# PSUM bank assignment and PE/DVE ordering in the closing steps of the chunked LSTM: last-row logits, row sums and gates

A Trainium2 kernel in raw Bass, reviewed for correctness before it was run.

## The reference

~~~python
import numpy as np
import jax
import jax.numpy as jnp
def _softmax(x, axis=-1):
    return jax.nn.softmax(x, axis=axis)
def _gelu(x):
    return jax.nn.gelu(x, approximate=True)
def _silu(x):
    return jax.nn.silu(x)
def _sigmoid(x):
    return jax.nn.sigmoid(x)
def _layernorm(x, axis=-1, eps=1e-05):
    m = jnp.mean(x, axis=axis, keepdims=True)
    v = jnp.var(x, axis=axis, keepdims=True)
    return (x - m) / jnp.sqrt(v + eps)
def _scatter_add(tgt, idx, src, axis=0):
    return tgt.at[idx].add(src)
def _segment_sum(src, seg, n):
    return jax.ops.segment_sum(src, seg, n)
kernel_name = 'mk_adj_ffn_d1_adj_r2_f2d2fd'
def setup_inputs(seed: int=0):
    np.random.seed(seed)
    _w = jnp.asarray
    def _rec_inputs():
        import jax
        import jax.numpy as jnp
        _gk = jax.random.key(seed)
        x = -8.776e-05 + 1 * jax.random.normal(jax.random.fold_in(_gk, 1), (10000, 128), jnp.float32)
        _w = (1.0 + jnp.arange(10000, dtype=jnp.float32)) ** (-0.5)
        _w = _w / _w.mean()
        _pij = jnp.clip(0.0016 * _w[:, None] * _w[None, :], 0.0, 1.0)
        _a = jax.random.uniform(jax.random.fold_in(_gk, 2), (10000, 10000)) < _pij
        _a = jnp.logical_or(_a, jnp.eye(10000, dtype=bool))
        _af = _a.astype(jnp.float32)
        _af = _af * jax.random.uniform(jax.random.fold_in(_gk, 3), (10000, 10000), jnp.float32, 0.05, 1)
        adj = _af
        return (x, adj)
    x, adj = _rec_inputs()
    def _L0_gnn_setup():
        import jax, jax.numpy as jnp
        import numpy as np
        N_USER = 10000
        N_ITEM = 10000
        HID = 128
        key = jax.random.key(seed)
        k1, k2, k3, k4, k5, k6, k7 = jax.random.split(key, 7)
        scale = 1.0 / np.sqrt(HID)
        return {'user_feat': jax.random.normal(k1, (N_USER, HID), dtype=jnp.float32), 'item_feat': jax.random.normal(k2, (N_ITEM, HID), dtype=jnp.float32), 'adj': jax.random.uniform(k3, (N_USER, N_ITEM), dtype=jnp.float32), 'W_item': jax.random.uniform(k4, (HID, HID), dtype=jnp.float32, minval=-scale, maxval=scale), 'b_item': jax.random.uniform(k5, (HID,), dtype=jnp.float32, minval=-scale, maxval=scale), 'W_user': jax.random.uniform(k6, (HID, HID), dtype=jnp.float32, minval=-scale, maxval=scale), 'b_user': jax.random.uniform(k7, (HID,), dtype=jnp.float32, minval=-scale, maxval=scale)}
    _L0_gnn_all = _L0_gnn_setup()
    _L0_gnn_in = {k: v for k, v in _L0_gnn_all.items() if k in ('item_feat', 'W_item', 'b_item', 'W_user', 'b_user')}
    del _L0_gnn_all
    def _L0_ffn_setup():
        import jax, jax.numpy as jnp
        import numpy as np
        B, T, D, H, L = (16, 2048, 128, 128, 2)
        def _lstm(x, W_ih, W_hh, b_ih, b_hh):
            x_proj = jnp.einsum('btd,gd->btg', x, W_ih) + b_ih + b_hh
            h0 = jnp.zeros((x.shape[0], W_hh.shape[1]), x.dtype)
            c0 = jnp.zeros_like(h0)
            def step(carry, xp):
                h, c = carry
                gates = xp + h @ W_hh.T
                i, f, g, o = jnp.split(gates, 4, axis=-1)
                c = jax.nn.sigmoid(f) * c + jax.nn.sigmoid(i) * jnp.tanh(g)
                h = jax.nn.sigmoid(o) * jnp.tanh(c)
                return ((h, c), h)
            _, hs = jax.lax.scan(step, (h0, c0), jnp.swapaxes(x_proj, 0, 1))
            return jnp.swapaxes(hs, 0, 1)
        key = jax.random.key(seed)
        ks = jax.random.split(key, 9)
        s = 1.0 / np.sqrt(H)
        u = lambda k, shape: jax.random.uniform(k, shape, jnp.float32, -s, s)
        return {'x': jax.random.normal(ks[0], (B, T, D), jnp.float32), 'W_ih': u(ks[1], (4 * H, D)), 'W_hh': u(ks[2], (4 * H, H)), 'b_ih': u(ks[3], (4 * H,)), 'b_hh': u(ks[4], (4 * H,)), 'W_lin': u(ks[5], (L, H)), 'b_lin': u(ks[6], (L,)), 'fw_att': jnp.full((1, H), 0.001, jnp.float32), 'bw_att': jnp.full((1, H), 0.001, jnp.float32)}
    _L0_ffn_all = _L0_ffn_setup()
    _L0_ffn_in = {k: v for k, v in _L0_ffn_all.items() if k in ('W_ih', 'W_hh', 'b_ih', 'b_hh', 'W_lin', 'b_lin', 'fw_att', 'bw_att')}
    del _L0_ffn_all
    return {'x': x, 'adj': adj, 'L0_gnn_item_feat': _L0_gnn_in['item_feat'], 'L0_gnn_W_item': _L0_gnn_in['W_item'], 'L0_gnn_b_item': _L0_gnn_in['b_item'], 'L0_gnn_W_user': _L0_gnn_in['W_user'], 'L0_gnn_b_user': _L0_gnn_in['b_user'], 'L0_ffn_W_ih': _L0_ffn_in['W_ih'], 'L0_ffn_W_hh': _L0_ffn_in['W_hh'], 'L0_ffn_b_ih': _L0_ffn_in['b_ih'], 'L0_ffn_b_hh': _L0_ffn_in['b_hh'], 'L0_ffn_W_lin': _L0_ffn_in['W_lin'], 'L0_ffn_b_lin': _L0_ffn_in['b_lin'], 'L0_ffn_fw_att': _L0_ffn_in['fw_att'], 'L0_ffn_bw_att': _L0_ffn_in['bw_att']}
def reference(x, adj, L0_gnn_item_feat, L0_gnn_W_item, L0_gnn_b_item, L0_gnn_W_user, L0_gnn_b_user, L0_ffn_W_ih, L0_ffn_W_hh, L0_ffn_b_ih, L0_ffn_b_hh, L0_ffn_W_lin, L0_ffn_b_lin, L0_ffn_fw_att, L0_ffn_bw_att):
    import jax
    import jax.numpy as jnp
    def _L0_gnn_ref(user_feat, item_feat, adj, W_item, b_item, W_user, b_user):
        import jax, jax.numpy as jnp
        import numpy as np
        N_USER = 10000
        N_ITEM = 10000
        HID = 128
        h = item_feat @ W_item.T + b_item
        b = user_feat @ W_user.T + b_user
        return jax.nn.relu(adj @ h + b)
    def _L0_ffn_ref(x, W_ih, W_hh, b_ih, b_hh, W_lin, b_lin, fw_att, bw_att):
        import jax, jax.numpy as jnp
        import numpy as np
        B, T, D, H, L = (16, 2048, 128, 128, 2)
        def _lstm(x, W_ih, W_hh, b_ih, b_hh):
            x_proj = jnp.einsum('btd,gd->btg', x, W_ih) + b_ih + b_hh
            h0 = jnp.zeros((x.shape[0], W_hh.shape[1]), x.dtype)
            c0 = jnp.zeros_like(h0)
            def step(carry, xp):
                h, c = carry
                gates = xp + h @ W_hh.T
                i, f, g, o = jnp.split(gates, 4, axis=-1)
                c = jax.nn.sigmoid(f) * c + jax.nn.sigmoid(i) * jnp.tanh(g)
                h = jax.nn.sigmoid(o) * jnp.tanh(c)
                return ((h, c), h)
            _, hs = jax.lax.scan(step, (h0, c0), jnp.swapaxes(x_proj, 0, 1))
            return jnp.swapaxes(hs, 0, 1)
        lstm_out = _lstm(x, W_ih, W_hh, b_ih, b_hh)
        logits = jnp.einsum('bth,lh->btl', lstm_out, W_lin) + b_lin
        g = jax.lax.stop_gradient(jnp.argmax(logits, axis=-1).astype(lstm_out.dtype))[..., None]
        w = g * lstm_out
        inc = jnp.cumsum(w, axis=1)
        prefix = inc - w
        suffix = inc[:, -1:, :] - inc
        return 2.0 * lstm_out + prefix * fw_att + suffix * bw_att
    x = x + _L0_gnn_ref(_layernorm(x, axis=-1), L0_gnn_item_feat, adj, L0_gnn_W_item, L0_gnn_b_item, L0_gnn_W_user, L0_gnn_b_user)
    x = x + _L0_ffn_ref(_layernorm(x, axis=-1)[None], L0_ffn_W_ih, L0_ffn_W_hh, L0_ffn_b_ih, L0_ffn_b_hh, L0_ffn_W_lin, L0_ffn_b_lin, L0_ffn_fw_att, L0_ffn_bw_att)[0]
    return x
_drawn_inputs = setup_inputs
def setup_inputs(seed=0):
    import zlib
    import numpy as np
    out = dict(_drawn_inputs(seed))
    spreads = {'L0_ffn_fw_att': (0.0010000000474974513, 0.6),
     'L0_ffn_bw_att': (0.0010000000474974513, 0.6)}
    factors = {}
    for name, (base, spread) in spreads.items():
        noise = np.random.default_rng([zlib.crc32(name.encode()), seed]).standard_normal(out[name].shape)
        drawn = base * np.exp(spread * noise) if base else spread * noise
        out[name] = jnp.asarray(drawn.astype(out[name].dtype))
    for name, factor in factors.items():
        out[name] = (out[name] * factor).astype(out[name].dtype)
    return out
~~~

## The kernel before

This version failed with a data race:

~~~text
PsumBankConflict: PSUM bank conflict (core 0): PE WRITE(psZ) and the earlier DVE READ(psZ) both use PSUM bank 7, partitions 0-31, and nothing orders them: the earlier instruction is DVE instruction #1987 and engine PE is only synchronized with DVE instructions through #1986. Two engines may not access one 2048-byte PSUM bank within the same 32-partition quadrant at the same time, reads included and whether or not their bytes overlap (here partitions 0-127 on DVE and 0-127 on PE): the bank is one single-ported RAM per partition and the hardware does not arbitrate. On trn2 the NEFF runs to completion and NRT reports TRAINIUM_NC_ERROR_TYPE_PSUM_COLLISION (NRT_EXEC_COMPLETED_WITH_ERR, code 1004), a colliding read can return corrupted data and a colliding Activation or DVE write is mostly dropped; measured for every pairing of a PE write, an Activation read or write and a DVE read or write in one block, clean across quadrants and across banks. Order the two with a semaphore wait, or put them on different banks. (neuron-cc's scheduler fences such pairs, in a pass concourse does not run; Tile serializes the accesses to each PSUM bank.)
[cut]
~~~

Parts that the change does not touch are left out, as marked.

~~~python
from contextlib import ExitStack
import concourse.bass as bass
from concourse import mybir
P = 128
N = 10000
HID = 128
NB = 20
BW = N // NB
CH = N // P
TAIL = N - CH * P
PIECES = 20
SIZES = [CH // PIECES + (r < CH % PIECES) for r in range(PIECES)]
STARTS = [sum(SIZES[:r]) for r in range(PIECES)]
MAXC = max(SIZES)
RAW = 4
CUT = 4
HALF = 2
HALVES = 2 * PIECES
LAST = PIECES - 1
assert PIECES % RAW == 0 and HALVES % CUT == 0 and SIZES[LAST] < MAXC == 2 * HALF
SUB = 4
SW = BW // SUB
QUADS = (CH + 1 + 3) // 4
AHEAD = 3
PARTS = (0, 1, 4, 8, 12, 16, QUADS)
EPS = 1e-5
K = 250
L = N // K
W = L
STEPS = W + L
KG = K // 2
HL = L // 2
PAIRS = L // 2
SLOTS = K + 1
WHOLE = BW // L
assert BW - WHOLE * L == HL
OUTS = 25
OW = N // OUTS
HANDOVER_TOL = 2.0 ** -19
assert K * L == N and OW % L == 0 and L % 8 == 0 and OW >= 3 * L
Z_BANK = (0, 2)
T_BANK = (4, 5)
D_BANK = (6, 7)
SUM_BANK, TOT_BANK = 0, 1
SHIFT_BANK, OK_BANK = 4, 2
CHECK_AFTER = 15
AT = dict(relu=1, x1=2, bias=2, rows2=3, stats2=4, pair2=5, eps2=6, scale2=7, norm2=8, back2=9, out2=10,
          rows1=12, stats1=13, pair1=14, eps1=15, scale1=16, norm1=17, back1=18, out1=19,
          store=9, load=11, wx=10)
def program(nc, xT, itemT, adj_main, adj_tail, w_itemT, b_item, w_userT, b_user, w_ihT, w_hhT,
            b_ih, b_hh, w_linT, b_lin, fw, bw, out):
    f32 = mybir.dt.float32
    f32r = mybir.dt.float32r
    i32 = mybir.dt.int32
    ALU = mybir.AluOpType
    ACT = mybir.ActivationFunctionType
    ds = bass.ds
    x1_dram = nc.dram_tensor("x1_copy", (P, N), f32).ap()
    ctx = ExitStack()
    with ctx:
        def sb(name, shape, dt=f32, where=ctx):
            return where.enter_context(nc.sbuf_tensor(name, shape, dt))
        def pb(name, shape, where=ctx):
            return where.enter_context(nc.psum_tensor(name, shape, f32))
        def sem(name):
            return ctx.enter_context(nc.semaphore(name))
        u = sb("u", [P, L * SLOTS])
        centre = sb("centre", [P, P])
        ident = sb("ident", [P, P])
        ones = sb("ones", [P, P])
        minus_half = sb("minus_half", [P, 1])
        inv_rows = sb("inv_rows", [2, P])
        wi = sb("wi", [P, HID])
        wu = sb("wu", [P, HID])
        bi = sb("bi", [P, HID])
        bu = sb("bu", [P, 1])
        wx = sb("wx", [P, 4 * HID])
        wh = sb("wh", [P, 4 * HID])
        wl = sb("wl", [P, 2])
        bl = sb("bl", [P, 2])
        wdc = sb("wdc", [P, 1])
        thr0 = sb("thr0", [P, 1])
        thr = sb("thr", [P, 1])
        fwc = sb("fwc", [P, 1])
        bwc = sb("bwc", [P, 1])
        hfw = sb("hfw", [P, 1])
        dfb = sb("dfb", [P, 1])
        mbw = sb("mbw", [P, 1])
        okmin = sb("okmin", [P, 1])
        flag = sb("flag", [P, 1], i32)
        total = sb("total", [P, 1])
        first = ExitStack()
        item_hi = sb("item_hi", [P, (CH + 1) * HID], f32r, first)
        item_lo = sb("item_lo", [P, (CH + 1) * HID], f32r, first)
# ... lines 95 to 119 left out
        y = sb("y", [P, N])
        hist = sb("hist", [P, L, K])
        C = sb("C", [P, K])
        go = sb("go", [P, 2, 2 * KG])
# ... lines 124 to 127 left out
        wd = sb("wd", [P, HID])
        gh = sb("gh", [P, 2, 2, K])
        mgh = sb("mgh", [P, 2, 2, K])
        run = sb("run", [P, 2, 2, K])
# ... lines 132 to 150 left out
        g_cum = sb("g_cum", [P, BW + 1])
        psZ = pb("psZ", [P, 8, 512])
        wi_in = sem("wi_in")
        w_in = sem("w_in")
# ... lines 155 to 202 left out
        d_ready = sem("d_ready")
        gated = sem("gated")
        run_ready = sem("run_ready")
        run_reset = sem("run_reset")
# ... lines 207 to 240 left out
        def cols(c0, n=1):
            return slice(c0 * BW, (c0 + n) * BW)
        def half_cols(r, h):
            n = HALF if h == 0 else SIZES[r] - HALF + (r == LAST)
            return n * BW, h * HALF * BW
        def by_pool(f):
            return f % 3 == 2
        def chunks_of(t, a, b):
            return t[:, a * L:b * L].rearrange("p (k l) -> p k l", l=L)
        def last_row(l):
            return x1[:, :].rearrange("p (k l) -> p k l", l=L)[:, :, l]
        def shift_of(a, b, t=None):
            return (shift if t is None else t)[:, a:b].unsqueeze(2).to_broadcast([P, b - a, L])
        def by_step(l0, l1, s0, s1):
            return u[:, :].rearrange("p (l s) -> p l s", s=SLOTS)[:, l0:l1, s0:s1]
        def zb(g, bank):
            return psZ[:, Z_BANK[g] + bank, 0:2 * KG]
        def tb(g, j, n=1):
            return psZ[:, T_BANK[g], j * KG:(j + n) * KG]
        def group(t, g):
            return t[:, g * KG:(g + 1) * KG]
        block = ctx.enter_context(nc.Block())
        @block.sync
        def _(sp):
# ... lines 265 to 268 left out
            load_items(1)
            def load_block(j, wait=True, move=True, prefetch=True, items={}):
                for r in range(PIECES):
                    if wait or r >= RAW:
# ... lines 273 to 312 left out
        def _(pool):
            pool.memset(ident[:, :], 0.0).then_inc(const_ready, 1)
            pool.memset(centre[:, :], -1.0 / HID).then_inc(const_ready, 1)
            pool.memset(ones[:, :], 1.0).then_inc(const_ready, 1)
            pool.memset(minus_half[:, :], -0.5).then_inc(const_ready, 1)
            pool.memset(inv_rows[:, :], 1.0 / HID).then_inc(const_ready, 1)
            pool.wait_ge(const_ready, 5)
            for m, d in ((ident, 1.0), (centre, 1.0 - 1.0 / HID)):
                pool.affine_select(out=m[:, :], in_=m[:, :], compare_op=ALU.not_equal, fill=d,
                                   base=0, pattern=[[-1, P]], channel_multiplier=1)\
# ... lines 323 to 345 left out
            pool.wait_ge(h_ready[1], W)
            pool.tensor_copy(cap_h[:, 2:K - 1], hist[:, L - 1, 3:K]).then_inc(cap_h_ready, 1)
            pool.wait_ge(run_ready, 1)
            pool.wait_ge(head_x, 3)
            def steps_of(t, i):
                return t[:, ds(2 * i, 2), :]
            def write_y(i, par):
                pool.wait_ge(run_c_ready, i + 1)
# ... lines 354 to 356 left out
            def sums(i, par, reset=False):
                pool.wait_ge(gated, i + 1)
                if reset:
                    pool.memset(run[:, par, 0, 0:3:2], 0.0).then_inc(run_reset, 1)
                    pool.wait_ge(run_reset, 1)
                pool.tensor_tensor(run[:, par, 1, :], run[:, par, 0, :], gh[:, par, 0, :], ALU.add)\
                    .then_inc(run_ready, 1)
                pool.wait_ge(run_ready, 2 * i + 2)
                if not (isinstance(i, int) and i == 0):
                    pool.wait_ge(run_c_ready, i)
                pool.tensor_tensor(run[:, 1 - par, 0, :], run[:, par, 1, :], gh[:, par, 1, :], ALU.add)\
                    .then_inc(run_ready, 1)
                if not (isinstance(i, int) and i == 0):
                    write_y(i - 1, 1 - par)
                rows = x1[:, :].rearrange("p (k l) -> p l k", l=L)[:, ds(2 * i, 2), :]
                pool.tensor_tensor(base[:, :, :], hist[:, ds(2 * i, 2), :], rows, ALU.add).then_inc(base_ready, 1)
                pool.wait_ge(base_ready, i + 1)
                pool.wait_ge(mgh_ready, i + 1)
# ... lines 375 to 378 left out
            sums(1, 1)
            with nc.gpsimd.Fori(1, PAIRS // 4) as i:
                sums(2 * i, 0)
                sums(2 * i + 1, 1)
            pool.wait_ge(h_ready[0], W + HL)
            pool.tensor_copy(cap_h[:, 1:2], hist[:, HL - 1, 0:1]).then_inc(cap_h_ready, 1)
            pool.tensor_copy(cap_h[:, 0:1], hist[:, HL - 1, 2:3]).then_inc(cap_h_ready, 1)
            sums(PAIRS // 2, 0, reset=True)
            sums(PAIRS // 2 + 1, 1)
            with nc.gpsimd.Fori(PAIRS // 4 + 1, PAIRS // 2 - 1) as i:
                sums(2 * i, 0)
                sums(2 * i + 1, 1)
            sums(PAIRS - 2, 0)
            pool.wait_ge(run_c_ready, PAIRS - 1)
            write_y(PAIRS - 2, 0)
            pool.wait_ge(y_ready, PAIRS - 1)
            pool.wait_ge(last_rows, 2)
            pool.wait_ge(shift_sb_ready, 1)
# ... lines 397 to 402 left out
        def _(act):
# ... lines 404 to 421 left out
            def normalise(m):
                act.wait_ge(ln_scale, m + 1)
                for s in range(SUB):
                    last = nc.scalar.activation(normed[0:SW, s * HID:(s + 1) * HID], psT[0:SW, s * HID:(s + 1) * HID],
                                                ACT.Identity, bias=shift_rows[:, s:s + 1], scale=rstd[:, s:s + 1])
                last.then_inc(ln_normed, 1)
            def out_v(m):
                act.wait_ge(ln_back, m + 1)
                nc.scalar.activation(v[:, :], psV[:, 0:BW], ACT.Copy).then_inc(v_ready, 1)
            def out_u(m, odd, pair):
# ... lines 432 to 435 left out
                nc.scalar.activation(steps[:, ds(first + 2 * BW // L * pair, WHOLE), :],
                                     psV[:, a:b].rearrange("p (s l) -> p s l", l=L), ACT.Copy, bias=1.0)
                half, a = (slice(HL, L), 0) if odd else (slice(0, HL), WHOLE * L)
                nc.scalar.activation(steps[:, ds(1 + WHOLE + 2 * BW // L * pair, 1), half],
                                     psV[:, a:a + HL].unsqueeze(1), ACT.Copy, bias=1.0).then_inc(u_ready, 1)
            def split_hi(j, r, h, wait=True):
                s = 2 * r + h
                n, at = half_cols(r, h)
                per_block = PIECES // RAW + (r % RAW == LAST % RAW)
                arrived = 16 * (per_block * j + r // RAW + 1 + (r == LAST))
                if h == 0:
                    act.wait_ge(raw_in[r % RAW], arrived)
                if wait or s >= CUT:
                    act.wait_ge(halves_done, HALVES * j + (s - CUT + 1))
                nc.scalar.activation(a_hi[:, s % CUT, 0:n], raw[:, r % RAW, at:at + n], ACT.Copy)\
                    .then_inc(hi_ready, 1)
            def body(j, wait=True, has2=True, has1=True, items=False, odd=0, pair=0):
                for r in range(PIECES):
                    split_hi(j, r, 0, wait)
# ... lines 455 to 476 left out
            normalise(0)
            body(0, wait=False, has2=False, items=True)
            with nc.scalar.Fori(0, NB // 2 - 1) as i:
                body(2 * i + 1, odd=0, pair=i)
# ... lines 481 to 493 left out
            def scale_gated(i, par):
                act.wait_ge(gated, i + 1)
                if not (isinstance(i, int) and i < 2):
                    act.wait_ge(own_ready, i - 1)
                nc.scalar.activation(mgh[:, par, :, :], gh[:, par, :, :], ACT.Copy, scale=mbw[:, 0:1])\
                    .then_inc(mgh_ready, 1)
            def scale_run(i, par):
# ... lines 501 to 523 left out
            lstm_pair(1, 1)
            with nc.scalar.Fori(1, PAIRS // 2 - 1) as i:
                lstm_pair(2 * i, 0)
                lstm_pair(2 * i + 1, 1)
            lstm(STEPS - 1, lambda: scale_gated(PAIRS - 2, 0))
            scale_run(PAIRS - 2, 0)
            act.wait_ge(total_ready, 1)
            nc.scalar.activation(shift[:, :], cum[:, 0:K], ACT.Identity, scale=dfb[:, 0:1], bias=total[:, 0:1])\
# ... lines 532 to 534 left out
            with act.If(redo > 0):
                with nc.scalar.Fori(0, N) as t:
                    act.wait_ge(g_z, t + 1)
                    nc.scalar.activation(g_gt[:, :], psZ[:, 0, 0:4], ACT.Tanh).then_inc(g_t, 1)
                    act.wait_ge(g_c, t + 1)
                    nc.scalar.activation(g_tanh[:, :], g_C[:, :], ACT.Tanh, scale=0.5).then_inc(g_th, 1)
# ... lines 541 to 545 left out
        def _(pe):
            def to_rows(m, par):
                if not (isinstance(m, int) and m == 0):
                    pe.wait_ge(ln_normed, m)
                for s in range(SUB):
                    last = pe.transpose(psT[0:SW, s * HID:(s + 1) * HID], xb[:, par, s * SW:(s + 1) * SW], ident[:, :])
                last.then_inc(ln_rows, 1)
            def to_columns(m, reader=None, count=0):
                pe.wait_ge(ln_normed, m + 1)
                if reader is not None:
                    pe.wait_ge(reader, count)
                for s in range(SUB):
                    last = pe.transpose(psV[:, s * SW:(s + 1) * SW], normed[0:SW, s * HID:(s + 1) * HID],
                                        ident[0:SW, 0:SW])
                last.then_inc(ln_back, 1)
            def body(j, par, has2=True, has1=True, items=False):
                bank = psG[:, par, 0:BW]
                for r in range(PIECES):
# ... lines 564 to 567 left out
                    for h in range(2):
                        s = 2 * r + h
                        pe.wait_ge(lo_ready, HALVES * j + s + 1)
                        for i in range(half_cols(r, h)[0] // BW):
# ... lines 572 to 578 left out
                            pe.matmul(bank, w_hi, lo, start=False, stop=False)
                            last = pe.matmul(bank, w_lo, hi, start=False, stop=(c == CH))
                        last.then_inc(halves_done, 1)
                    if items and r == 0:
                        to_columns(0)
                    if items and r == AT["wx"]:
                        pe.wait_ge(wx_in, 48)
                        pe.matmul(psW[:, :], centre[:, :], wx[:, :], start=True, stop=False)
                        pe.matmul(psW[:, :], inv_rows[:, :], bb, start=False, stop=True).then_inc(wx_psum, 1)
                    if items and r == AT["bias"]:
                        pe.wait_ge(w_in, 16 * 7)
# ... lines 590 to 605 left out
            def item_quad(q):
# ... lines 607 to 612 left out
                for c in range(4 * q, min(4 * q + 4, CH + 1)):
                    rows = P if c < CH else TAIL
                    last = pe.matmul(psI[0:rows, q % 2, (c % 4) * HID:(c % 4 + 1) * HID],
                                     u[:, L + c * P:L + c * P + rows], wi[:, :], start=True, stop=True)
                last.then_inc(item_psum, 1)
            pe.wait_ge(const_ready, 7)
            item_quad(0)
# ... lines 620 to 622 left out
            item_quad(2)
            body(0, 0, has2=False, items=True)
            with nc.tensor.Fori(0, NB // 2 - 1) as i:
                body(2 * i + 1, 1)
# ... lines 627 to 630 left out
            to_columns(2 * NB - 1, u_ready, NB - 1)
            def from_input(n, g, row, late=0, wait=True, alone=False):
                cols_in = u[:, ds(row * SLOTS + late + g * KG, KG)]
                for bank in range(2):
                    if wait:
                        pe.wait_ge((t0_ready, t1_ready)[bank][g], n)
                    for j in range(2):
                        q = 2 * bank + j
                        last = pe.matmul(zb(g, bank)[:, j * KG:(j + 1) * KG], wx[:, q * HID:(q + 1) * HID], cols_in,
                                         start=(j == 0), stop=alone, skip_group_check=True)
                    if alone:
                        last.then_inc((z0_ready, z1_ready)[bank][g], 1)
            def from_state(n, g, row):
                pe.wait_ge(h_ready[g], n)
                for bank in range(2):
                    for j in range(2):
                        q = 2 * bank + j
                        last = pe.matmul(zb(g, bank)[:, j * KG:(j + 1) * KG], wh[:, q * HID:(q + 1) * HID],
                                         hist[:, row, g * KG:(g + 1) * KG], start=False, stop=True,
                                         skip_group_check=True)
                    last.then_inc((z0_ready, z1_ready)[bank][g], 1)
            def logits(row, par, half):
                pe.matmul(psZ[:, D_BANK[par], half * K:(half + 1) * K], wd[:, :], hist[:, row, :],
                          start=True, stop=True).then_inc(d_ready, 1)
            def lstm(n, row, next_row, late=0):
                from_state(n, 0, row)
                from_state(n, 1, row)
                for g in range(2):
                    from_input(n + 1, g, next_row, late)
            def lstm_pair(i, par, more=True):
                for half in range(2):
                    n = W + 2 * i + half + 1
                    from_state(n, 0, 2 * i + half)
                    from_state(n, 1, 2 * i + half)
                    if half == 0 and not (isinstance(i, int) and i < 2):
                        pe.wait_ge(gated, i - 1)
                    logits(2 * i + half, par, half)
                    if more or half == 0:
                        for g in range(2):
                            from_input(n + 1, g, 2 * i + half + 2, 1)
            pe.wait_ge(prep, 12)
            pe.wait_ge(u_ready, NB)
            pe.wait_ge(special, 2)
            for g in range(2):
                from_input(0, g, 0, wait=False, alone=True)
            for g in range(2):
                from_input(1, g, 1)
            for n in range(1, 4):
                lstm(n, n - 1, n + 1)
            with nc.tensor.Fori(1, W // 4 - 1) as i:
                for r in range(4):
                    lstm(4 * i + r, 4 * i + r - 1, 4 * i + r + 1)
            for n in range(W - 4, W - 1):
                lstm(n, n - 1, n + 1)
            pe.wait_ge(special, 4)
            lstm(W - 1, W - 2, 0, 1)
            lstm(W, W - 1, 1, 1)
            pe.wait_ge(wd_ready, 2)
            pe.wait_ge(head_h, 1)
            pe.matmul(psZ[:, D_BANK[1], 0:L], wd[:, :], h_head[:, :], start=True, stop=True).then_inc(head_d, 1)
            lstm_pair(0, 0)
            pe.wait_ge(head_steps, 1)
            lstm_pair(1, 1)
            with nc.tensor.Fori(1, PAIRS // 4 - 1) as i:
                lstm_pair(2 * i, 0)
                lstm_pair(2 * i + 1, 1)
            pe.wait_ge(special, 5)
            with nc.tensor.Fori(PAIRS // 4 - 1, PAIRS // 2 - 1) as i:
                lstm_pair(2 * i, 0)
                lstm_pair(2 * i + 1, 1)
            lstm_pair(PAIRS - 2, 0)
            from_state(STEPS - 1, 0, L - 2)
            from_state(STEPS - 1, 1, L - 2)
            pe.wait_ge(gated, PAIRS - 2)
            logits(L - 2, 1, 0)
            def add_up(w, columns, at, first=False, last=False):
                return pe.matmul(psZ[:, SUM_BANK, at * K:(at + 1) * K], w[:, :], columns, start=first, stop=last,
                                 skip_group_check=True)
            def add_total(columns, first=False, last=False):
                return pe.matmul(psZ[:, TOT_BANK, 0:K], ident[:, :], columns, start=first, stop=last)
            pe.wait_ge(t1_ready[0], STEPS)
            pe.wait_ge(t1_ready[1], STEPS)
            pe.wait_ge(run_ready, 2 * PAIRS - 1)
            add_up(ident, hist[:, L - 2, :], 0, first=True)
            add_total(run[:, 1, 0, :], first=True)
            pe.wait_ge(h_ready[0], STEPS)
            pe.wait_ge(h_ready[1], STEPS)
            logits(L - 1, 1, 1)
            pe.wait_ge(gated, PAIRS)
            add_total(gh[:, 1, 0, :])
            pe.wait_ge(dfd_ready, 1)
            add_up(dfd, run[:, 1, 0, :], 0)
            add_up(ident, last_row(L - 2), 0, last=True).then_inc(row_sums, 1)
            pe.wait_ge(gated, PAIRS + 1)
            add_total(gh[:, 1, 1, :], last=True).then_inc(totals, 1)
            add_up(ident, hist[:, L - 1, :], 1)
            add_up(dfd, run[:, 1, 0, :], 1)
            add_up(dfd, gh[:, 1, 0, :], 1)
            add_up(ident, last_row(L - 1), 1, last=True).then_inc(row_sums, 1)
            pe.wait_ge(check, 5)
            pe.matmul(psZ[:, OK_BANK, 0:1], ones[:, :], okmin[:, :], start=True, stop=True).then_inc(ok_sum, 1)
            pe.wait_ge(flag_ready, 1)
            redo = pe.value_load(flag[0:1, 0:1], min_val=0, max_val=1)
            with pe.If(redo > 0):
                pe.wait_ge(g_restored, 2)
                with nc.tensor.Fori(0, K) as k:
                    with nc.tensor.Fori(0, L) as l:
                        pe.wait_ge(g_h, k * L + l + 1)
                        for q in range(4):
                            pe.matmul(psZ[:, 0, q:q + 1], wx[:, q * HID:(q + 1) * HID],
                                      u[:, ds(l * SLOTS + k + 1, 1)], start=True, stop=False)
                            last = pe.matmul(psZ[:, 0, q:q + 1], wh[:, q * HID:(q + 1) * HID], g_H[:, :],
                                             start=False, stop=True)
                        last.then_inc(g_z, 1)
                pe.wait_ge(g_hist, N)
                with nc.tensor.Fori(0, NB) as f:
                    pe.wait_ge(g_out, 4 * f + 1)
                    pe.matmul(psZ[:, 2, 0:BW], wd[:, :], y[:, ds(f * BW, BW)], start=True, stop=True)\
                        .then_inc(g_d, 1)
        @block.vector
        def _(dve):
            def stats(m):
                dve.wait_ge(ln_rows, m + 1)
                for s in range(SUB):
                    dve.bn_stats(moments[:, s, :], psT[0:SW, s * HID:(s + 1) * HID]).then_inc(ln_moments, 1)
            def pair_up(m):
                dve.wait_ge(ln_moments, SUB * (m + 1))
                dve.tensor_tensor(mean_gap[:, :], moments[:, :, 1], moments[:, :, 4], ALU.subtract).then_inc(ln_pair, 1)
                dve.tensor_tensor(spread[:, :], moments[:, :, 2], moments[:, :, 5], ALU.add).then_inc(ln_pair, 1)
                dve.tensor_tensor(mean_sum[:, :], moments[:, :, 1], moments[:, :, 4], ALU.add).then_inc(ln_pair, 1)
            def eps(m):
                dve.wait_ge(ln_pair, 3 * (m + 1))
                dve.tensor_tensor(gap_sq[:, :], mean_gap[:, :], mean_gap[:, :], ALU.mult).then_inc(ln_terms, 1)
                dve.tensor_scalar(spread[:, :], spread[:, :], 1.0 / HID, EPS, ALU.mult, ALU.add).then_inc(ln_terms, 1)
                dve.wait_ge(ln_terms, 2 * (m + 1))
                dve.scalar_tensor_tensor(var[:, :], gap_sq[:, :], 0.25, spread[:, :], ALU.mult, ALU.add)\
                    .then_inc(ln_eps, 1)
            def row_scale(m):
                dve.wait_ge(ln_rstd, m + 1)
                dve.scalar_tensor_tensor(shift_rows[:, :], mean_sum[:, :], -0.5, rstd[:, :], ALU.mult, ALU.mult)\
                    .then_inc(ln_scale, 1)
            def add_relu(j):
                dve.wait_ge(relu_done, j + 1)
                dve.tensor_tensor(xb[:, j % 2, :], xb[:, j % 2, :], rl[:, :], ALU.add).then_inc(x1_ready, 1)
            def split_lo(j, r, h):
                s = 2 * r + h
                n, at = half_cols(r, h)
                dve.wait_ge(hi_ready, HALVES * j + s + 1)
                dve.tensor_tensor(a_lo[:, s % CUT, 0:n], raw[:, r % RAW, at:at + n],
                                  a_hi[:, s % CUT, 0:n].bitcast(f32), ALU.subtract).then_inc(lo_ready, 1)
            def item_sum_part(q):
                n = min(4, CH + 1 - 4 * q)
                dve.wait_ge(item_psum, q + 1)
                if q < QUADS - 1:
                    dst = u[:, L + 4 * q * P:L + (4 * q + n) * P]
                    dve.tensor_tensor(dst.rearrange("p (c h) -> p c h", h=HID),
                                      psI[:, q % 2, 0:n * HID].rearrange("p (c h) -> p c h", h=HID),
                                      bi[:, :].unsqueeze(1).to_broadcast([P, n, HID]), ALU.add)\
                        .then_inc(item_sum, 1)
                    return
                dve.memset(sq[:, 0:n * HID], 0.0).then_inc(prep, 1)
                dve.wait_ge(prep, 1)
# ... lines 793 to 798 left out
            def item_lo_part(q):
# ... lines 800 to 802 left out
                dve.tensor_tensor(item_lo[:, 4 * q * HID:(4 * q + n) * HID], src,
                                  item_hi[:, 4 * q * HID:(4 * q + n) * HID].bitcast(f32), ALU.subtract)\
                    .then_inc(item_ready, 1)
            def body(j, has2=True, has1=True, items=False):
                for r in range(PIECES):
                    split_lo(j, r, 0)
# ... lines 809 to 839 left out
            row_scale(0)
            body(0, has2=False, items=True)
            dve.wait_ge(wx_psum, 1)
            dve.tensor_scalar(wx[:, 0:2 * HID], psW[:, 0:2 * HID], 0.5, None, ALU.mult).then_inc(prep, 1)
# ... lines 844 to 865 left out
            dve.wait_ge(dfb_ready, 1)
            dve.tensor_scalar(dfd[:, :], ident[:, :], dfb[:, 0:1], None, ALU.mult).then_inc(dfd_ready, 1)
            dve.tensor_scalar(thr[:, :], thr0[:, :], 2.0, None, ALU.mult).then_inc(wd_ready, 1)
            dve.tensor_scalar(wd[:, :], ones[:, :], wdc[:, 0:1], None, ALU.mult).then_inc(wd_ready, 1)
            dve.wait_ge(zeroed, 1)
# ... lines 871 to 881 left out
            def state(n, g, row):
                dve.wait_ge(th_ready[g], n + 1)
                dve.scalar_tensor_tensor(hist[:, row, g * KG:(g + 1) * KG], go[:, g, KG:2 * KG], 1.0, tb(g, 3),
                                         ALU.add, ALU.mult).then_inc(h_ready[g], 1)
            def lstm(n, row):
# ... lines 887 to 892 left out
            def gate(i, par):
                dve.wait_ge(d_ready, 2 * i + 2)
                if not (isinstance(i, int) and i < 2):
                    dve.wait_ge(run_ready, 2 * i - 1)
                    dve.wait_ge(mgh_ready, i - 1)
                d = psZ[:, D_BANK[par], 0:2 * K].rearrange("p (s k) -> p s k", k=K)
                dve.scalar_tensor_tensor(gh[:, par, :, :], d, thr[:, 0:1], hist[:, ds(2 * i, 2), :],
                                         ALU.is_gt, ALU.mult).then_inc(gated, 1)
            def lstm_pair(i, par):
                lstm(W + 2 * i + 2, 2 * i + 2)
                gate(i, par)
                lstm(W + 2 * i + 3, 2 * i + 3)
            with nc.vector.Fori(0, W // 4) as i:
                for r in range(4):
                    lstm(4 * i + r, 4 * i + r)
            dve.wait_ge(h_ready[0], W)
            dve.tensor_copy(h_head[:, :], hist[:, :, 1]).then_inc(head_h, 1)
            dve.wait_ge(c_ready[0], W)
            dve.wait_ge(c_ready[1], W)
            dve.tensor_copy(cap_c[:, 2:K - 1], C[:, 3:K]).then_inc(cap_ready, 1)
            dve.wait_ge(wd_ready, 2)
            lstm(W, 0)
            lstm(W + 1, 1)
            dve.wait_ge(head_d, 1)
            dve.scalar_tensor_tensor(gh_head[:, :], psZ[:, D_BANK[1], 0:L], thr[:, 0:1], h_head[:, :],
                                     ALU.is_gt, ALU.mult).then_inc(head_steps, 1)
            lstm_pair(0, 0)
            dve.wait_ge(dfb_ready, 1)
            dve.wait_ge(head_x, 3)
            dve.wait_ge(head_steps, 1)
            dve.tensor_tensor_scan(cum_head[:, 1:L + 1], gh_head[:, :], gh_head[:, :], cum_head[:, 0:1],
                                   ALU.add, ALU.bypass).then_inc(head_steps, 1)
            dve.scalar_tensor_tensor(y_head[:, :], gh_head[:, :], mbw[:, 0:1], h_head[:, :], ALU.mult, ALU.add)\
                .then_inc(head_steps, 1)
            lstm_pair(1, 1)
            dve.wait_ge(head_steps, 3)
            dve.scalar_tensor_tensor(y_head[:, :], cum_head[:, 0:L], dfb[:, 0:1], y_head[:, :], ALU.mult, ALU.add)\
                .then_inc(head_steps, 1)
            dve.tensor_copy(cum[:, 1:2], cum_head[:, L:L + 1]).then_inc(cum_ready, 1)
            dve.wait_ge(head_steps, 4)
            dve.tensor_tensor(y_head[:, :], y_head[:, :], x1_head[:, :], ALU.add).then_inc(head_steps, 1)
            with nc.vector.Fori(1, PAIRS // 4 - 1) as i:
                lstm_pair(2 * i, 0)
                lstm_pair(2 * i + 1, 1)
            lstm_pair(PAIRS // 2 - 2, 0)
            dve.wait_ge(c_ready[0], W + HL)
            dve.tensor_copy(cap_c[:, 1:2], C[:, 0:1]).then_inc(cap_ready, 1)
            dve.tensor_copy(cap_c[:, 0:1], C[:, 2:3]).then_inc(cap_ready, 1)
            lstm_pair(PAIRS // 2 - 1, 1)
            with nc.vector.Fori(PAIRS // 4, PAIRS // 2 - 1) as i:
                lstm_pair(2 * i, 0)
                lstm_pair(2 * i + 1, 1)
            dve.wait_ge(cap_h_ready, 3)
            lstm_pair(PAIRS - 2, 0)
            def gate_row(half):
                dve.scalar_tensor_tensor(gh[:, 1, half, :], psZ[:, D_BANK[1], half * K:(half + 1) * K], thr[:, 0:1],
                                         hist[:, L - 2 + half, :], ALU.is_gt, ALU.mult).then_inc(gated, 1)
            def last_y(half):
                dve.wait_ge(row_sums, half + 1)
                dve.scalar_tensor_tensor(last_row(L - 2 + half), gh[:, 1, half, :], mbw[:, 0:1],
                                         psZ[:, SUM_BANK, half * K:(half + 1) * K], ALU.mult, ALU.add)\
                    .then_inc(last_rows, 1)
            dve.wait_ge(d_ready, L - 1)
            dve.wait_ge(run_ready, 2 * PAIRS - 3)
            dve.wait_ge(mgh_ready, PAIRS - 2)
            gate_row(0)
            dve.wait_ge(d_ready, L)
            gate_row(1)
            last_y(0)
            tot = psZ[:, TOT_BANK, :]
            dve.wait_ge(totals, 1)
            dve.wait_ge(cum_ready, 1)
            dve.tensor_tensor(cum[:, 0:1], tot[:, 1:2], cum[:, 1:2], ALU.add).then_inc(cum_ready, 1)
            dve.wait_ge(cum_ready, 2)
            dve.tensor_tensor(cum[:, 2:3], tot[:, 0:1], cum[:, 0:1], ALU.add).then_inc(cum_ready, 1)
            dve.wait_ge(cum_ready, 3)
            dve.tensor_tensor_scan(cum[:, 3:K + 1], tot[:, 2:K], hist[:, 0, 2:K], cum[:, 2:3], ALU.add, ALU.bypass)\
                .then_inc(cum_ready, 1)
            last_y(1)
            dve.wait_ge(cum_ready, 4)
            dve.scalar_tensor_tensor(total[:, :], cum[:, K:K + 1], -1.0, mbw[:, :], ALU.mult, ALU.mult)\
                .then_inc(total_ready, 1)
            dve.wait_ge(total_ready, 1)
            shift_ps = psZ[:, SHIFT_BANK, 0:K]
            dve.tensor_scalar(shift_ps, cum[:, 0:K], dfb[:, 0:1], total[:, 0:1], ALU.mult, ALU.add)\
                .then_inc(shift_ready, 1)
            dve.wait_ge(shift_ready, 1)
            dve.wait_ge(y_ready, PAIRS - 1)
            dve.wait_ge(last_rows, 2)
            def add_shift(f):
                a, b = max(f * OW // L, 3), (f + 1) * OW // L
                dve.tensor_tensor(chunks_of(y, a, b), chunks_of(y, a, b), shift_of(a, b, shift_ps), ALU.add)\
                    .then_inc(out_ready_v, 1)
            for f in range(1, CHECK_AFTER):
                if not by_pool(f):
                    add_shift(f)
            dve.wait_ge(c_ready[0], STEPS)
            dve.wait_ge(c_ready[1], STEPS)
            dve.wait_ge(h_ready[0], STEPS)
            dve.wait_ge(h_ready[1], STEPS)
            dve.wait_ge(cap_ready, 3)
            dve.tensor_tensor(dif[:, 0:K - 1], hist[:, L - 1, 0:K - 1], cap_h[:, :], ALU.subtract).then_inc(check, 1)
            dve.tensor_tensor(dif[:, K - 1:], C[:, 0:K - 1], cap_c[:, :], ALU.subtract).then_inc(check, 1)
            dve.wait_ge(check, 2)
            dve.tensor_tensor(dif[:, :], dif[:, :], dif[:, :], ALU.mult).then_inc(check, 1)
            dve.wait_ge(check, 3)
            dve.tensor_scalar(dif[:, :], dif[:, :], HANDOVER_TOL ** 2, None, ALU.is_le).then_inc(check, 1)
            dve.wait_ge(check, 4)
            dve.tensor_reduce(okmin[:, :], dif[:, :], mybir.AxisListType.X, ALU.min).then_inc(check, 1)
            for f in range(CHECK_AFTER, OUTS):
                if not by_pool(f):
# ... lines 1004 to 1012 left out
            dve.wait_ge(ok_sum, 1)
            dve.tensor_scalar(flag[:, :], psZ[:, OK_BANK, 0:1], float(P) - 0.5, None, ALU.is_lt).then_inc(flag_ready, 1)
            dve.wait_ge(flag_ready, 1)
            redo = dve.value_load(flag[0:1, 0:1], min_val=0, max_val=1)
            with dve.If(redo > 0):
# ... lines 1018 to 1039 left out
                with nc.vector.Fori(0, NB) as f:
# ... lines 1041 to 1043 left out
                    dve.wait_ge(g_d, f + 1)
                    dve.scalar_tensor_tensor(g_gh[:, :], psZ[:, 2, 0:BW], thr[:, 0:1], rows, ALU.is_gt, ALU.mult)\
                        .then_inc(g_out, 1)
                    dve.wait_ge(g_out, 4 * f + 3)
# ... lines 1048 to 1064 left out
def kernel(x, adj, L0_gnn_item_feat, L0_gnn_W_item, L0_gnn_b_item, L0_gnn_W_user, L0_gnn_b_user,
# ... lines 1066 to 1085 left out
    for name, a in host:
        a = np.ascontiguousarray(a)
        arrays[f"in_{name}"] = a
        args.append(nc.dram_tensor(f"in_{name}", a.shape, mybir.dt.from_np(a.dtype), kind="ExternalInput").ap())
    out = nc.dram_tensor("out_0", (HID, N), mybir.dt.float32, kind="ExternalOutput").ap()
    program(nc, *args, out)
    r = run_bass_kernel_spmd(nc, [arrays], core_ids=[0])
    return np.ascontiguousarray(r.results[0]["out_0"].T)
~~~

## The change

The final pair of LSTM rows is handled outside the pair loop. PE forms the logits and accumulates the output sums for rows L-2 and L-1, while DVE gates those rows and finishes them. The change gives each row its own banks: the last row's logits go to the other logits bank, after a wait on that bank's previous gate, and the two row sums go to banks 0 and 3, each opening its own accumulation group. PE can then work on one row while DVE reads the other, without both touching one bank.

~~~diff
--- before.py
+++ after.py
@@ -40,9 +40,9 @@
 assert K * L == N and OW % L == 0 and L % 8 == 0 and OW >= 3 * L
 Z_BANK = (0, 2)
 T_BANK = (4, 5)
 D_BANK = (6, 7)
-SUM_BANK, TOT_BANK = 0, 1
+SUM_BANK, TOT_BANK = (0, 3), 1
 SHIFT_BANK, OK_BANK = 4, 2
 CHECK_AFTER = 15
 AT = dict(relu=1, x1=2, bias=2, rows2=3, stats2=4, pair2=5, eps2=6, scale2=7, norm2=8, back2=9, out2=10,
           rows1=12, stats1=13, pair1=14, eps1=15, scale1=16, norm1=17, back1=18, out1=19,
@@ -703,9 +703,9 @@
             from_state(STEPS - 1, 1, L - 2)
             pe.wait_ge(gated, PAIRS - 2)
             logits(L - 2, 1, 0)
             def add_up(w, columns, at, first=False, last=False):
-                return pe.matmul(psZ[:, SUM_BANK, at * K:(at + 1) * K], w[:, :], columns, start=first, stop=last,
+                return pe.matmul(psZ[:, SUM_BANK[at], 0:K], w[:, :], columns, start=first, stop=last,
                                  skip_group_check=True)
             def add_total(columns, first=False, last=False):
                 return pe.matmul(psZ[:, TOT_BANK, 0:K], ident[:, :], columns, start=first, stop=last)
             pe.wait_ge(t1_ready[0], STEPS)
@@ -714,17 +714,18 @@
             add_up(ident, hist[:, L - 2, :], 0, first=True)
             add_total(run[:, 1, 0, :], first=True)
             pe.wait_ge(h_ready[0], STEPS)
             pe.wait_ge(h_ready[1], STEPS)
-            logits(L - 1, 1, 1)
+            pe.wait_ge(gated, PAIRS - 1)
+            logits(L - 1, 0, 0)
             pe.wait_ge(gated, PAIRS)
             add_total(gh[:, 1, 0, :])
             pe.wait_ge(dfd_ready, 1)
             add_up(dfd, run[:, 1, 0, :], 0)
             add_up(ident, last_row(L - 2), 0, last=True).then_inc(row_sums, 1)
             pe.wait_ge(gated, PAIRS + 1)
             add_total(gh[:, 1, 1, :], last=True).then_inc(totals, 1)
-            add_up(ident, hist[:, L - 1, :], 1)
+            add_up(ident, hist[:, L - 1, :], 1, first=True)
             add_up(dfd, run[:, 1, 0, :], 1)
             add_up(dfd, gh[:, 1, 0, :], 1)
             add_up(ident, last_row(L - 1), 1, last=True).then_inc(row_sums, 1)
             pe.wait_ge(check, 5)
@@ -944,14 +945,14 @@
                 lstm_pair(2 * i + 1, 1)
             dve.wait_ge(cap_h_ready, 3)
             lstm_pair(PAIRS - 2, 0)
             def gate_row(half):
-                dve.scalar_tensor_tensor(gh[:, 1, half, :], psZ[:, D_BANK[1], half * K:(half + 1) * K], thr[:, 0:1],
+                dve.scalar_tensor_tensor(gh[:, 1, half, :], psZ[:, D_BANK[1 - half], 0:K], thr[:, 0:1],
                                          hist[:, L - 2 + half, :], ALU.is_gt, ALU.mult).then_inc(gated, 1)
             def last_y(half):
                 dve.wait_ge(row_sums, half + 1)
                 dve.scalar_tensor_tensor(last_row(L - 2 + half), gh[:, 1, half, :], mbw[:, 0:1],
-                                         psZ[:, SUM_BANK, half * K:(half + 1) * K], ALU.mult, ALU.add)\
+                                         psZ[:, SUM_BANK[half], 0:K], ALU.mult, ALU.add)\
                     .then_inc(last_rows, 1)
             dve.wait_ge(d_ready, L - 1)
             dve.wait_ge(run_ready, 2 * PAIRS - 3)
             dve.wait_ge(mgh_ready, PAIRS - 2)
~~~

## The check

The check is the build for the chip, then a run in the instruction-level simulator with its race detector on. The run must end, and the outputs must be finite and agree with the reference within bounds. The ways it can end:

A. it passes
B. a data race: two accesses to the same memory (SBUF, PSUM or DRAM) that nothing orders, a PSUM bank conflict among them
C. a semaphore race: a wait that different increments can meet, or an increment or clear that is not ordered with a wait and can change what the wait sees
D. deadlock or hang: instructions wait on each other for ever, whether the build finds the cycle, the simulator stops, or the run times out
E. NaN or inf turns up in an output or on the way
F. wrong values: finite, but they differ from the reference by more than the check allows
G. a read of memory that was never written or still holds another tile's data, or an access out of bounds
H. the build refuses the kernel: no space, an operand or instruction that the hardware rules do not allow, or a check of the builder such as low-precision accumulation
I. the chip stops the program with an error

## The review, before the run

Constants: L = 40, PAIRS = 20, K = 250, STEPS = 80. The Trainium skill's PSUM page says two engines may not touch one bank in one quadrant at once, even on disjoint columns, so each bank in the tail needs a closed order.

**Bank 7 (the reported conflict).** PE writes it in `logits(L - 2, 1, 0)` after `gated` >= 18, which is gate(17), its last DVE reader. DVE reads it in `gate_row(0)` after `d_ready` >= 39. PE does not write it again. Closed.

**Bank 6.** `logits(L - 1, 0, 0)` writes columns 0:250. The previous reader is gate(18, 0), the 19th increment of `gated`, and `pe.wait_ge(gated, PAIRS - 1)` is exactly 19. `gate_row(1)` reads `D_BANK[1 - half]` = bank 6, columns 0:K, after `d_ready` >= 40. Row, bank and columns agree. Closed.

**Bank 0.** Row 38's sum ends with `row_sums` = 1, and `last_y(0)` reads after it. PE's remaining sums now go to bank 3, so the old half-bank overlap is gone. Only the redo branch writes bank 0 again.

**Bank 3.** This was `zb(1, 1)`. `pe.wait_ge(t1_ready[1], STEPS)` covers ACT's last read of it, the same semaphore that guards `from_input`. The new `first=True` is needed, because no earlier matmul of this sum clears the bank's bits. `last_y(1)` reads after `row_sums` >= 2, and PE leaves the bank alone afterwards.

**Bank 1.** `add_total` finishes with `totals`, and DVE reads after it. PE is then in bank 3.

**Bank 2.** `OK_BANK` follows `h_ready[1]` >= 80, which depends on all of group 1's step-79 activations. DVE reads after `ok_sum`.

**Bank 4.** `shift_ps` is written by DVE after `state` has waited on `th_ready[0]` = 80, ACT's last access.

**Counts.**
- `d_ready`: 19 pairs × 2 = 38, then 39 and 40.
- `gated`: 19 from pairs 0–18, then 20 and 21; PE waits for 18, 19, 20, 21 in that order.
- `run_ready`: it starts at 1, so pair 18 ends at 39 = 2·PAIRS − 1, which PE waits for.

**Deadlock.** Pool's `sums(18)` already needs `gated` >= 19, and PE waits for its `run_ready` before the new wait, so that wait adds no edge. From PE, `gate_row(0)` needs only `d_ready` = 39, which PE gives before it blocks. `gate_row(1)` needs 40, which comes before PE's wait for `gated` = 20. No cycle.

**SBUF reuse.** `gate_row` overwrites `gh[:, 1]` after `run_ready` >= 37 (Pool done with pair 17) and `mgh_ready` >= 18 (ACT done). `last_y` reads `gh` behind `row_sums`, which follows PE's waits on `gated`, so the same-engine read after write is covered too. `run[:, 1, 0]` is the output of `sums(18, 0)`. `last_y(0)` overwrites `last_row(38)` only after PE has read it.

**Values.** The row 38 sum is hist + x1 + dfd·run. The row 39 sum adds dfd·gh[38]. The total is run + gh[38] + gh[39]. All match the prefix formula. The first matmul of each group has `start=True`, and the groups sit in separate banks.

**Legality.** Each of these DVE operations has at most one PSUM input, and 250 fp32 columns fit a bank. A hidden use of `SUM_BANK` as an integer would break the build; both visible uses were updated.

**Least trusted.** The tail after `logits(L - 1, …)` never ran in the failed version. There PE and DVE use `last_row`, a stride-40 view of x1, while Pool's `write_y(18)` may still be writing the output. The bytes are disjoint rows (36/37 against 38/39) if `y` and `x1` share storage, which the left-out lines hide; a race check by bounding range would complain. PE's ordering after the x1 load also runs through Pool's `run_ready`. The handover check against 2^-19 must hold, or the 10000-step redo runs; 40 warm-up steps with forget gates near one half leave ample margin.

Chances: A 74%, B 11%, C 2%, D 2%, E 1%, F 6%, G 1%, H 2%, I 1%.

Forecast: A.

## The result

The version read memory that it had not written, or went out of bounds.

~~~text
RuntimeError: Attempt to read data for sbuf tensor y (id: 50) accessed memory that's potentially conflicting with
  - item_lo (line 62, 
~~~

## The repair

A later version passed the same check. Against the failing version:

~~~diff
--- before.py
+++ after.py
@@ -241,20 +241,20 @@
         def cols(c0, n=1):
             return slice(c0 * BW, (c0 + n) * BW)
         def half_cols(r, h):
             n = HALF if h == 0 else SIZES[r] - HALF + (r == LAST)
             return n * BW, h * HALF * BW
         def by_pool(f):
             return f % 3 == 2
         def chunks_of(t, a, b):
             return t[:, a * L:b * L].rearrange("p (k l) -> p k l", l=L)
-        def last_row(l):
-            return x1[:, :].rearrange("p (k l) -> p k l", l=L)[:, :, l]
+        def last_row(t, l):
+            return t[:, :].rearrange("p (k l) -> p k l", l=L)[:, :, l]
         def shift_of(a, b, t=None):
             return (shift if t is None else t)[:, a:b].unsqueeze(2).to_broadcast([P, b - a, L])
         def by_step(l0, l1, s0, s1):
             return u[:, :].rearrange("p (l s) -> p l s", s=SLOTS)[:, l0:l1, s0:s1]
         def zb(g, bank):
             return psZ[:, Z_BANK[g] + bank, 0:2 * KG]
         def tb(g, j, n=1):
             return psZ[:, T_BANK[g], j * KG:(j + n) * KG]
         def group(t, g):
@@ -715,25 +715,25 @@
             add_total(run[:, 1, 0, :], first=True)
             pe.wait_ge(h_ready[0], STEPS)
             pe.wait_ge(h_ready[1], STEPS)
             pe.wait_ge(gated, PAIRS - 1)
             logits(L - 1, 0, 0)
             pe.wait_ge(gated, PAIRS)
             add_total(gh[:, 1, 0, :])
             pe.wait_ge(dfd_ready, 1)
             add_up(dfd, run[:, 1, 0, :], 0)
-            add_up(ident, last_row(L - 2), 0, last=True).then_inc(row_sums, 1)
+            add_up(ident, last_row(x1, L - 2), 0, last=True).then_inc(row_sums, 1)
             pe.wait_ge(gated, PAIRS + 1)
             add_total(gh[:, 1, 1, :], last=True).then_inc(totals, 1)
             add_up(ident, hist[:, L - 1, :], 1, first=True)
             add_up(dfd, run[:, 1, 0, :], 1)
             add_up(dfd, gh[:, 1, 0, :], 1)
-            add_up(ident, last_row(L - 1), 1, last=True).then_inc(row_sums, 1)
+            add_up(ident, last_row(x1, L - 1), 1, last=True).then_inc(row_sums, 1)
             pe.wait_ge(check, 5)
             pe.matmul(psZ[:, OK_BANK, 0:1], ones[:, :], okmin[:, :], start=True, stop=True).then_inc(ok_sum, 1)
             pe.wait_ge(flag_ready, 1)
             redo = pe.value_load(flag[0:1, 0:1], min_val=0, max_val=1)
             with pe.If(redo > 0):
                 pe.wait_ge(g_restored, 2)
                 with nc.tensor.Fori(0, K) as k:
                     with nc.tensor.Fori(0, L) as l:
                         pe.wait_ge(g_h, k * L + l + 1)
@@ -944,19 +944,19 @@
                 lstm_pair(2 * i, 0)
                 lstm_pair(2 * i + 1, 1)
             dve.wait_ge(cap_h_ready, 3)
             lstm_pair(PAIRS - 2, 0)
             def gate_row(half):
                 dve.scalar_tensor_tensor(gh[:, 1, half, :], psZ[:, D_BANK[1 - half], 0:K], thr[:, 0:1],
                                          hist[:, L - 2 + half, :], ALU.is_gt, ALU.mult).then_inc(gated, 1)
             def last_y(half):
                 dve.wait_ge(row_sums, half + 1)
-                dve.scalar_tensor_tensor(last_row(L - 2 + half), gh[:, 1, half, :], mbw[:, 0:1],
+                dve.scalar_tensor_tensor(last_row(y, L - 2 + half), gh[:, 1, half, :], mbw[:, 0:1],
                                          psZ[:, SUM_BANK[half], 0:K], ALU.mult, ALU.add)\
                     .then_inc(last_rows, 1)
             dve.wait_ge(d_ready, L - 1)
             dve.wait_ge(run_ready, 2 * PAIRS - 3)
             dve.wait_ge(mgh_ready, PAIRS - 2)
             gate_row(0)
             dve.wait_ge(d_ready, L)
             gate_row(1)
             last_y(0)
~~~

## Why

**The fault.** The last two rows of every chunk are finished into the wrong tensor. `last_row` always returns a view of x1:

`return x1[:, :].rearrange("p (k l) -> p k l", l=L)[:, :, l]`

`last_y` uses that view as its destination: `dve.scalar_tensor_tensor(last_row(L - 2 + half), gh[:, 1, half, :], mbw[:, 0:1], ...`. So rows 38 and 39 overwrite x1, and y does not receive them before `add_shift`.

**What y does receive.** Pool calls `write_y(i - 1, 1 - par)` from `sums` for i = 1 to 18, which covers pairs 0 to 17. It then calls `write_y(PAIRS - 2, 0)`, which is pair 18. That makes 19 pairs, as `dve.wait_ge(y_ready, PAIRS - 1)` expects, or rows 0 to 37 at two rows per pair. The body of `write_y` is left out. Its name, its semaphore and the repair agree that it fills y.

With L = 40, the missing rows are columns 38 and 39 of each of the 250 chunks, or 500 of the 10,000 columns of y.

**The read.** `add_shift` updates y in place over whole chunks: `dve.tensor_tensor(chunks_of(y, a, b), chunks_of(y, a, b), ...`. `chunks_of` takes all 40 columns of each chunk. On DVE the first call is f = 1. There OW = 400, a = 10 and b = 20, so the read covers y columns 400 to 799. Columns 438, 439, 478, 479 and so on, 20 in all, have no writer.

**Why the message names `item_lo`.** `item_lo` is allocated on the separate stack `first = ExitStack()`, and y by a later `sb("y", [P, N])`. The message says the bytes read through y potentially conflict with `item_lo`. This fits y reusing that space, with the unwritten columns still counted as `item_lo`'s.

**The bank changes have nothing to do with it.** The version before the change has the same `last_row` and `last_y` destination. Its run was reported as a bank 7 conflict between a PE write and a DVE read; by the waits in the code these are `logits(L - 1, 1, 1)` and `gate_row(0)`, which come ahead of `add_shift` in code order. The run after the change reports no bank conflict and reaches a read of y.

**The repair.** `last_row` takes the tensor as an argument. One line cures the fault: `last_row(y, L - 2 + half)` as the destination in `last_y`. The waits it needs were already there. DVE waits `dve.wait_ge(last_rows, 2)` before `add_shift`, and Pool has `pool.wait_ge(last_rows, 2)` before its share. Now those waits cover real writes to y.

This is a cure and not a silenced check, because the final rows reach the tensor that gets the shift. The two PE lines become `last_row(x1, L - 2)` and `last_row(x1, L - 1)`. They read the residual input as before and only follow the new signature.

The pass also shows that x1 is not another name for y. Had they been one, the repair would have changed nothing.

**Not settled.** The message is cut and names no instruction. The first bad read may be DVE's `add_shift` or Pool's share of the same work, whose lines are left out. Forty columns at the start of the sequence go through `y_head`, so how many of the 500 reach the output from y is not settled either.

## On a chip

Yes, by the code: on a chip nothing writes those columns of y first, so `add_shift` would add the shift to leftover bytes and the finished rows would stay in x1. If the output is stored from y, as the in-place `add_shift` suggests, about 2 of every 40 output rows would be wrong with no error raised; this was not run.

## The review in hindsight

The step that went wrong is in "Least trusted": "The bytes are disjoint rows (36/37 against 38/39) if `y` and `x1` share storage, which the left-out lines hide". The review stood on the right place, but treated shared storage only as a possible race. It did not ask what follows if the two are separate: `last_y` then writes x1, and rows 38 and 39 of y have no writer.

The declaration of x1 is left out, so aliasing could not be excluded outright. But `y = sb("y", [P, N])` is a visible allocation of its own, and `add_shift` reads `chunks_of(y, a, b)` over all 40 columns. Listing the writers of y gives 19 pairs, 38 rows. By the printed lines the kernel could be right only if x1 were y, and that condition deserved far more than 1% on G and 6% on F.

"Values" has the same gap. It checks what the sums of rows 38 and 39 contain, and says they match, without following where `last_y` stores them. `add_shift`, the consumer behind the `last_rows` wait, is not discussed.

The bank and semaphore counts agree with the run, which reports no PSUM conflict. The remark that the tail had not run before was also to the point.

## What to carry to other kernels

When a change removes a failure that stopped the run early, review the code after that point as if it were new: this fault was already in the earlier version. For each tensor that a late whole-tensor pass reads, list its writers and count the columns they cover, special-cased first and last trips included. A wait on a semaphore shows at most that earlier work is finished, not that its result went to the tensor about to be read. A helper with a fixed tensor inside it, used both as source and as destination, needs its destination use checked separately.
